# A change to a kernel

A Trainium2 kernel in raw Bass. Each change is traced through the code before it is run; then its result is given, and at the end why.

## The inputs

From the reference program:

~~~python
kernel_name = 'mk_decoder_postln_d1_seqx_r2_21c912'
~~~

The reference program's inputs, by name, type and shape:

~~~text
x: float32 [4, 2048, 512]
ctx_1024: float32 [4, 154, 512]
mask_Bx1x1xS2_ik0: int32 [4, 1, 1, 154]
L0_attn_W_qk: float32 [512, 512]
L0_attn_W_v: float32 [512, 512]
L0_attn_alibi_slope: float32 [1]
L0_xattn_Wv: float32 [512, 512]
L0_xattn_Wk: float32 [512, 512]
L0_xattn_Wq: float32 [512, 512]
L0_xattn_Wo: float32 [512, 512]
L0_ffn_Wv: float32 [512, 512]
L0_ffn_bv: float32 [512]
L0_ffn_Wg: float32 [8, 512]
L0_ffn_bg: float32 [8]
L0_ffn_Wp: float32 [8, 8, 512]
L0_ffn_alpha: float32 []
L0_ffn_g_r: float32 [8]
L0_ffn_b_r: float32 [8]
L0_ffn_g_c: float32 [8]
L0_ffn_b_c: float32 [8]
L0_ffn_W1: float32 [8, 32, 512]
L0_ffn_b1: float32 [8, 32]
L0_ffn_W2: float32 [8, 512, 32]
L0_ffn_b2: float32 [8, 512]
~~~

## The kernel

This version passes the check below. Parts that the changes do not touch are left out, as marked.

~~~python
from contextlib import ExitStack
import concourse.bass as bass
from concourse import mybir
P = 128
B, S, D = 4, 2048, 512
C = D // P
NT = S // P
CTX = 154
CREM = CTX - P
Q = 32
HEADS, DH = 16, 32
E, INNER, PV = 8, 32, 8
EPS = 1e-5
GW = E + E * PV + E * INNER
# ... lines 15 to 31 left out
    def __init__(self, engine, sem, per_pass, before=0):
        self.engine, self.sem, self.per_pass, self.n, self.before = engine, sem, per_pass, 0, before
# ... lines 34 to 37 left out
class Weight:
    def __init__(self, nc, scope, name, dram):
        rows, n = dram.shape
        self.chunks, self.dram = rows // P, dram
        self.taken = self.chunks + (name == "w2")
        shape = [P, self.chunks, n]
        self.high = scope.enter_context(nc.sbuf_tensor(f"post_{name}_hi", shape, F32R))
        with ExitStack() as first:
            self.whole = first.enter_context(nc.sbuf_tensor(f"post_{name}", shape, F32))
        self.low = scope.enter_context(nc.sbuf_tensor(f"post_{name}_lo", shape, F32R))
# ... lines 48 to 53 left out
    def take_high(self, act, c):
        act.wait_ge(self.loaded, 16)
        act.activation(self.high[:, c, :], self.whole[:, c, :], ACT.Copy).then_inc(self.high_taken, 1)
    def take_low(self, dve, c):
        dve.wait_ge(self.high_taken, c + 1)
        dve.tensor_tensor(self.low[:, c, :], self.whole[:, c, :], self.high[:, c, :].bitcast(F32),
                          ALU.subtract).then_inc(self.low_taken, 1)
    def low_rows_into_high(self, dve, c, rows):
        dve.wait_ge(self.low_taken, self.chunks)
# ... lines 63 to 69 stand in the diff
    def scored(i, k):
        last, single = NCH[i] - 1, i % 4 == 0 and i > 0
        start = 512 * k - (P if single and k == last else 0)
        end = min(512 * (k + 1) - (P if single and k == last - 1 else 0), (i + 1) * P)
        return start, end - start
    def step(name, *at, ahead=False):
        return (name, ahead, *at)
    def weighted(i, between):
        n = NCH[i]
        steps = [step("pT", i, 0)] + between[0]
        for k in range(n):
            steps += [step("pT", i, k + 1)] * (k + 1 < n) + [step("pv", i, k)]
            steps += [step("out", i)] * (k == n - 1)
            steps += between[1] if k == 0 else between[2] if k == n - 2 else []
        return steps + between[3]
# ... lines 85 to 90 stand in the diff
            steps += [step("x1", i - 2)] * (i > 1)
            splits = [step("xT", j) for j in (2 * i + LEAD, 2 * i + LEAD + 1) if j < NT]
            vs = [[step("v", 2 * i + 1)], [step("v", 2 * i + 2)]] if i < PAIRS else [[], []]
            if i == 0:
# ... lines 95 to 110 stand in the diff
             "loop": loop_steps(True), "last": loop_steps(False)}
    uses = {"tr": {kind: [s for s in plan if s[0] in ("qT", "pT")] for kind, plan in PLANS.items()},
            "mm": {kind: [s for s in plan if s[0] in ("q", "v") or (s[0] == "pv" and s[-1] == 0)]
                   for kind, plan in PLANS.items()}}
    def position(ring, kind, i, key, per=1):
        before = sum(KINDS[other] * len(uses[ring][other]) for other in list(KINDS)[:list(KINDS).index(kind)])
# ... lines 117 to 124 left out
    with ExitStack() as scope:
        def sb(name, shape, dt=F32):
            return scope.enter_context(nc.sbuf_tensor("attn_" + name, shape, dt))
        def sem(name):
# ... lines 129 to 135 stand in the diff
                return early.enter_context(nc.sbuf_tensor("ctx_" + name, shape, dt))
            ctx_sb = early_sb("ctx", [P, C, NB])
            ctx_wk = early_sb("wk", [P, C, D])
            ctx_wv = early_sb("wv", [P, C, D])
            ctx_kT = early_sb("kT_all", [P, B, C, CTX])
            ctx_vm = early_sb("vm_all", [P, B, D])
            ctx_vr = early_sb("vr_all", [P, B, C, P])
            mask_in = early_sb("mask_in", [1, B, CTX], I32)
            mask_row = early_sb("mask_row", [1, B, CTX])
# ... lines 145 to 147 left out
        v = split("v", [P, NT, D])
        wqk = split("wqk", [P, C, D])
        wv = split("wv", [P, C, D])
        bias = sb("alibi", [P, S])
        probs = [sb(f"probs{i}", [P, S]) for i in range(2)]
        pT = [split(f"pT{i}", [P, 512]) for i in range(2)]
        qT = split("qT", [P, C, P])
# ... lines 155 to 160 stand in the diff
        row_sum = sb("row_sum", [P, 2])
        inv_sum = sb("inv_sum", [P, 1])
        stats = sb("stats", [P, 6])
        moments = sb("moments", [P, 2])
        spread = sb("spread", [P, 1])
# ... lines 166 to 172 stand in the diff
        bank = scores + trp + mmp
        c_loaded = sem("c_loaded")
        c_wv_loaded = sem("c_wv_loaded")
# ... lines 176 to 195 left out
        stored = [sem(f"a_stored{i}") for i in range(2)]
# ... lines 197 to 203 left out
        s_full = sem("a_s_full")
        s_free = sem("a_s_free")
        max_ready = sem("a_max_ready")
        exp_done = sem("a_exp_done")
        pv_done = sem("a_pv_done")
        moments_ready = sem("a_moments_ready")
# ... lines 210 to 215 stand in the diff
        def iterations(engine, body):
            body("first", 0, 0)
            with engine.Fori(0, B - 1) as i:
                body("loop", i, i)
            body("last", B - 1, 0)
# ... lines 221 to 229 left out
        def _(sp):
            sp.dma_start(stage[1][:, :, 0:GW], fold["gate_wT"].rearrange("(c p) n -> p c n", p=P)).then_inc(fold_loaded, 16)
            sp.dma_start(stage[0], fold["wv"].rearrange("(c p) n -> p c n", p=P)).then_inc(fold_loaded, 16)
            sp.dma_start(fold_bv[:], fold["bv_columns"]).then_inc(fold_loaded, 16)
            sp.dma_start(fold_bg[:], fold["gate_b"]).then_inc(fold_loaded, 16)
            sp.dma_start(ctx_sb[:], ctx["ctxT"].rearrange("(c p) n -> p c n", p=P)).then_inc(c_loaded, 16)
            sp.dma_start(ctx_wk[:], ctx["wkT"].rearrange("(c p) n -> p c n", p=P)).then_inc(c_loaded, 16)
            sp.dma_start(ctx_wv[:], ctx["wvT"].rearrange("(c p) n -> p c n", p=P)).then_inc(c_wv_loaded, 16)
            sp.dma_start(mask_in[:], ctx["mask"].rearrange("(a b) n -> a b n", a=1)).then_inc(c_mask_loaded, 16)
            sp.wait_ge(fold_full, C + 1)
            sp.dma_start(stage[0], wqk_d.rearrange("(c p) n -> p c n", p=P)).then_inc(weight_in, 16)
            sp.wait_ge(weight_in, 16)
            sp.dma_start(stage[1], wvT_d.rearrange("(c p) n -> p c n", p=P)).then_inc(weight_in, 16)
            sp.dma_start(slope[:], slope_d.broadcast_to([P, 1])).then_inc(slope_in, 16)
            with sp.Fori(0, B) as b:
                for j in range(NT):
                    sp.wait_ge(xT_lo, b * NT + (FROM_ONE + max(j - 1, 0)))
                    sp.dma_start(x_in[j % 2][:], xT_tiles[bass.ds(b * NT + j, 1)].rearrange("a p n -> p (a n)")) \
                      .then_inc(x_in_full[j % 2], 16)
            sp.wait_ge(s_full, B * ROWS + FROM_ONE)
            sp.wait_ge(v_full, B * NT)
# ... lines 251 to 253 left out
        def _(pool):
            pool.memset(ctx_vr[:], 0.0).then_inc(c_preset, 1)
            pool.memset(ident[:], 0.0).then_inc(constants, 1)
# ... lines 257 to 263 left out
            pool.tensor_scalar(bias[:], bias[:], slope[:, 0:1], None, ALU.mult).then_inc(constants, 1)
# ... lines 265 to 271 left out
            pool.dma_start(fold["gate_wT_d"].rearrange("(c p) n -> p c n", p=P), folded[:]).then_inc(c_stored, 16)
            pool.dma_start(fold["gate_b_d"], fold_bg[:]).then_inc(c_stored, 16)
            pool.wait_ge(c_mask_made, 1)
            pool.dma_start(ctx["mask_d"].rearrange("(a b) n -> a b n", a=1), mask_row[:]).then_inc(c_stored, 16)
            pool.wait_ge(c_k_kept, 8)
            pool.dma_start(ctx["kT_d"].rearrange("b p n -> p b n"), ctx_kT[:].rearrange("p b c n -> p b (c n)")) \
                .then_inc(c_stored, 16)
            pool.wait_ge(c_v_kept, B)
# ... lines 280 to 291 stand in the diff
                    if i > 0:
                        pool.wait_ge(moments_ready, b * NT + i)
                        pool.tensor_tensor(spread[:], moments[:, 1:2], eps[:], ALU.add).then_inc(spread_ready, 1)
                        pool.wait_ge(spread_ready, b * NT + i)
                        pool.tensor_tensor(rstd[:], spread[:], minus_half[:], ALU.pow).then_inc(rstd_ready, 1)
                        pool.wait_ge(x1_ready, b * NT + i)
# ... lines 298 to 306 stand in the diff
            for h in range(C):
                for d in range(C):
# ... lines 309 to 326 left out
            for b in range(B):
                for part, at, n in ((0, b * CTX, P), (1, b * CTX + P, CREM)):
                    pe.wait_ge(c_k_kept, b + 4 * part + 1)
# ... lines 330 to 335 left out
            for free in (s_full, pv_done):
                pe.sem_inc(free, FROM_ONE)
            def body(kind, batch, n):
# ... lines 339 to 396 left out
        def _(act):
            for h in range(C):
                act.wait_ge(fold_full, h + 1)
                act.activation(folded[:, h, :], bank[4 + h][:, 0:GW], ACT.Copy).then_inc(fold_kept, 1)
            for c in range(C):
                for pair in range(2):
                    act.wait_ge(c_k_full, 2 * c + pair + 1)
                    act.activation(ctx_kT[:, 2 * pair:2 * pair + 2, c, :],
                                   bank[2 * c + pair][:, 0:2 * CTX].rearrange("p (b n) -> p b n", b=2),
                                   ACT.Copy).then_inc(c_k_kept, 1)
            for w, pair in enumerate((wqk, wv)):
                act.wait_ge(weight_in, 16 * (w + 1))
                act.activation(pair[0][:], stage[w], ACT.Copy).then_inc(weight_hi, 1)
            def body(kind, batch, n):
                for key in PLANS[kind]:
                    what, ahead, i, *part = key
                    b = batch + 1 if ahead else batch
                    if what == "xT":
                        act.wait_ge(x_in_full[i % 2], 16 * (b * (NT // 2) + i // 2 + 1))
                        act.wait_ge(s_full, b * ROWS + FROM_ONE)
                        act.activation(xT[0][:, :, i * P:(i + 1) * P], x_in[i % 2][:].rearrange("p (c n) -> p c n", c=C),
                                       ACT.Copy).then_inc(xT_hi, 1)
                    elif what == "v":
                        if kind == "first":
                            act.wait_ge(c_stored, 96)
                        act.wait_ge(v_full, b * NT + i + 1)
                        act.activation(v[0][:, i, :], mmp[bank_of("mm", kind, key)][:], ACT.Copy).then_inc(v_hi, 1)
                    elif what == "q":
                        act.wait_ge(q_full, b * NT + i + 1)
                        k = bank_of("mm", kind, key)
                        act.activation(q_row[:], mmp[k][:], ACT.Copy, scale=float(D) ** -0.5).then_inc(mm_free[k], 1)
                    elif what == "qT":
                        act.wait_ge(tr_full, position("tr", kind, n, key) + 1)
                        act.activation(qT[0][:], trp[bank_of("tr", kind, key)][:].rearrange("p (c n) -> p c n", c=C),
                                       ACT.Copy).then_inc(tr_hi, 1)
                    elif what == "pT":
                        k = part[0]
                        m = CUM[i] + k
                        act.wait_ge(pv_done, b * ROWS + (FROM_ONE + max(m - 1, 0)))
                        act.wait_ge(tr_full, position("tr", kind, n, key) + 1)
# ... lines 437 to 442 stand in the diff
                        act.wait_ge(max_ready, b * NT + i + 1)
                        act.activation(probs[i % 2][:, 0:(i + 1) * P], probs[i % 2][:, 0:(i + 1) * P], ACT.Exp,
                                       bias=neg_max[:, i % 2:i % 2 + 1],
                                       accum_out=row_sum[:, i % 2:i % 2 + 1]).then_inc(exp_done, 1)
            iterations(act, body)
        @block.vector
        def _(dve):
# ... lines 450 to 453 left out
            for w, pair in enumerate((wqk, wv)):
                dve.wait_ge(weight_hi, w + 1)
                dve.tensor_tensor(pair[1][:], stage[w], pair[0][:].bitcast(F32), ALU.subtract).then_inc(weight_lo, 1)
# ... lines 457 to 468 left out
            dve.wait_ge(c_v_kept, B)
            for free in (*tr_free, *mm_free, s_free):
                dve.sem_inc(free, FROM_ONE)
            def body(kind, batch, n):
# ... lines 473 to 475 left out
                for key in PLANS[kind]:
# ... lines 477 to 479 left out
                    if what == "xT":
                        dve.wait_ge(xT_hi, b * NT + i + 1)
                        dve.tensor_tensor(xT[1][:, :, i * P:(i + 1) * P],
                                          x_in[i % 2][:].rearrange("p (c n) -> p c n", c=C),
                                          xT[0][:, :, i * P:(i + 1) * P].bitcast(F32), ALU.subtract).then_inc(xT_lo, 1)
# ... lines 485 to 489 left out
                    elif what == "qT":
                        k = bank_of("tr", kind, key)
                        dve.wait_ge(tr_hi, position("tr", kind, n, key) + 1)
                        dve.tensor_tensor(qT[1][:], trp[k][:].rearrange("p (c n) -> p c n", c=C),
                                          qT[0][:].bitcast(F32), ALU.subtract).then_inc(tr_free[k], 1)
                    elif what == "pT":
# ... lines 496 to 499 left out
                        dve.tensor_tensor(pT_lo[:, 0:w], trp[k][:, 0:w], pT_hi[:, 0:w].bitcast(F32),
                                          ALU.subtract).then_inc(tr_free[k], 1)
                    elif what == "scores":
# ... lines 503 to 505 left out
                        dve.wait_ge(s_full, b * ROWS + (FROM_ONE + CUM[i] + k + 1))
# ... lines 507 to 514 left out
                    elif what == "out":
# ... lines 516 to 521 left out
                        out_of_bank(dve, "mm", kind, n, ("pv", False, i, 0))
                        chain.link(dve.bn_stats(stats[:], r[:]), b)
                        dve.sem_inc(passed, 1)
                        dve.bn_aggr(moments[:], stats[:]).then_inc(moments_ready, 1)
                    elif what == "w":
                        ready[0].take_low(dve, i)
                    elif what == "x1":
# ... lines 529 to 537 stand in the diff
    EXPS = HALF
# ... lines 539 to 556 stand in the diff
        "F": """
            ranks gate_exp yv.0 weigh hT.0 hT.1 yw.0 ye.0 yv.1 yw.1 ye.1 ys.0 hT.2 y.0 yv.2 yw.2 ye.2 ys.1 hT.3 y.1
            yv.3 yw.3 ye.3 ys.2 y.2 ys.3 y.3
# ... lines 560 to 576 stand in the diff
            for ring, names in (("tr", TRANSPOSES), ("mm", PRODUCTS), ("hi", SPLIT))}
    def before_kind(ring, kind):
        earlier = list(KINDS)[:list(KINDS).index(kind)]
        return sum(KINDS[other] * len(uses[ring][other]) for other in earlier)
    def position(ring, kind, i, key, per=1):
# ... lines 582 to 592 left out
    with ExitStack() as scope:
        def sb(name, shape, dt=F32):
            return scope.enter_context(nc.sbuf_tensor("post_" + name, shape, dt))
        def sem(name):
            return scope.enter_context(nc.semaphore("p_" + name))
        def split(name, shape):
            return sb(name + "_hi", shape, F32R), sb(name + "_lo", shape, F32R)
        gate_weight = Weight(nc, scope, "wg", wg_d)
        wq, wo, wv, w2 = (weight.pair for weight in ready)
        wg = gate_weight.pair
        whole = [ready[1], ready[2], gate_weight, ready[3]]
        kT = sb("kT", [P, C, CTX])
# ... lines 605 to 613 stand in the diff
        pT = sb("pT", [P, 5, TR])
        inv_wide = sb("inv_wide", [P, 4, 2, 4, Q])
        inverse = sb("inverse", [P, TR])
        attended = sb("attended", [P, TR])
        ones = sb("ones", [P, 1])
        oT = split("oT", [P, C, TR])
        x2 = sb("x2", [P, T, D])
        x2T = [split(f"x2T{t}", [P, C, P]) for t in range(T)]
        gate = sb("gate", [P, T, GW])
        hid = sb("hid", [P, T, HP])
        hT = [(sb(f"hT{i}_hi", [P, 3, P], F32R), sb(f"hT{i}_lo", [P, 2, P], F32R)) for i in range(2)]
        y = [sb(f"y{i}", [P, D]) for i in range(2)]
        bg = sb("bg", [P, GW])
        alpha = sb("alpha", [P, 1])
        gains = sb("gains", [P, 2, E])
        shifts = sb("shifts", [P, 2, E])
        before = sb("before", [P, E, E])
# ... lines 631 to 633 left out
        unused = sb("unused", [P, 2])
# ... lines 635 to 650 left out
        norm = sb("norm", [P, T, E])
# ... lines 652 to 666 left out
        scores = scope.enter_context(nc.psum_tensor("p_scores", [P, 4, 512], F32))
        trp = [scope.enter_context(nc.psum_tensor(f"p_trp{i}", [P, 512], F32)) for i in range(2)]
        mmp = [scope.enter_context(nc.psum_tensor(f"p_mmp{i}", [P, 512], F32)) for i in range(2)]
        small_in = sem("small_in")
        constants = sem("constants")
# ... lines 672 to 678 stand in the diff
        tr_full = sem("tr_full")
        tr_hi = sem("tr_hi")
        tr_free = [sem(f"tr_free{i}") for i in range(2)]
        mm_full = sem("mm_full")
        mm_free = [sem(f"mm_free{i}") for i in range(2)]
        q_out = sem("q_out")
        s_full = sem("s_full")
        s_kept = sem("s_kept")
        s_out = sem("s_out")
# ... lines 688 to 691 left out
        out_ready = sem("out_ready")
        oT_hi_ready = sem("oT_hi_ready")
        oT_ready = sem("oT_ready")
        x2_stats = sem("x2_stats")
        mo_a_ready = sem("mo_a_ready")
# ... lines 697 to 715 left out
        stored = [sem(f"stored{i}") for i in range(2)]
# ... lines 717 to 720 left out
        def high_taken(engine, kind, i, *key):
            engine.wait_ge(tr_hi, position("hi", kind, i, key) + 1)
# ... lines 723 to 725 left out
        def iterations(engine, body):
            body("Q", 0, None, None, None, 0)
            body("QAW", 1, 0, None, None, 0)
            body("QAM", 2, 1, 0, None, 0)
            with engine.Fori(0, G - 3) as i:
                body("QAMF", i + 3, i + 2, i + 1, i, i)
            body("AMF", None, G - 1, G - 2, G - 3, 0)
            body("MF", None, None, G - 1, G - 2, 0)
            body("F", None, None, None, G - 1, 0)
        @block.sync
        def _(sp):
            def load_small():
                for t, src in ((bg, bg_d), (alpha, alpha_d)):
# ... lines 739 to 746 stand in the diff
            def load_keys(g):
                b = g // (NT // T)
                sp.dma_start(mask_row[:], mask_d[bass.ds(b, 1)].broadcast_to([P, CTX])).then_inc(keys_in, 16)
                sp.dma_start(kT[:].rearrange("p c n -> p (c n)"),
                             kT_d[bass.ds(b, 1)].rearrange("a p n -> p (a n)")).then_inc(keys_in, 16)
            def load_values(g):
                b = g // (NT // T)
# ... lines 754 to 793 stand in the diff
            pool.memset(hid[:], 0.0).then_inc(constants, 1)
            pool.memset(minus_half[:], -0.5).then_inc(constants, 1)
# ... lines 796 to 807 left out
            pool.wait_ge(ready[2].loaded, 16)
            for c in range(C):
                square_part = ready[2].whole[:, c, c * P:(c + 1) * P]
                pool.tensor_tensor(square_part, square_part, ident[:], ALU.add).then_inc(identity_added, 1)
            def body(kind, q, a, m, f, i):
                for what, *at in PLANS[kind]:
                    t = at[0] if at else 0
                    if what == "norm":
                        g = q if t == 0 else a
                        k = t % 2
                        pool.wait_ge(inv_ready, g * NH + t + 1)
# ... lines 819 to 826 left out
                    elif what == "oT":
                        pool.wait_ge(oT_hi_ready, a * C + t + 1)
                        pool.tensor_tensor(oT[1][:, t, :], attended[:], oT[0][:, t, :].bitcast(F32), ALU.subtract) \
                            .then_inc(oT_ready, 1)
# ... lines 831 to 843 left out
                    elif what == "ga":
                        pool.wait_ge(norm2_ready, m * T + t + 1)
                        pool.tensor_tensor(norm[:, t, :], norm2[:, t, :], plus_half[:], ALU.pow).then_inc(norm_ready, 1)
                    elif what == "wa":
                        pool.wait_ge(mo_a_ready, m * T + t + 1)
# ... lines 849 to 862 left out
            for k, free in enumerate(stored):
                pool.dma_start(unused[:, k:k + 1], alpha_d.broadcast_to([P, 1])).then_inc(free, 16)
            iterations(pool, body)
            for k in range(2):
                pool.wait_ge(stored[k], 16 * G * T // 2 + 16)
        @block.tensor
        def _(pe):
            pe.wait_ge(constants, 12)
            def body(kind, q, a, m, f, i):
# ... lines 872 to 879 left out
                def tr_out(*key):
                    k, n = bank_use("tr", kind, i, *key)
                    pe.wait_ge(tr_free[k], n + 1)
                def turn(src, chunks, *key):
                    out = tr_bank(*key)
                    for c in range(chunks):
                        last = pe.transpose(out[:, c * P:(c + 1) * P], src[:, c * P:(c + 1) * P], ident[:])
                    last.then_inc(tr_full, 1)
                for weight in {"Q": ready[:1], "QAM": [ready[1], gate_weight], "QAMF": ready[2:]}.get(kind, ()):
# ... lines 889 to 906 stand in the diff
                        c, pair = divmod(at, 2)
                        if at == 0:
                            pe.wait_ge(keys_in, 32 * (g + 1))
                        if pair == 0:
                            pe.wait_ge(q_out, g * C + c + 1)
                        pe.wait_ge(s_out, g * NH + at)
                        for t2 in range(2):
                            t = 2 * pair + t2
                            for r in range(4):
                                rows = slice(32 * r, 32 * r + 32)
# ... lines 917 to 919 left out
                        last.then_inc(s_full, 1)
                    elif what == "pT":
                        k = part[0]
                        if k < 2:
                            pe.wait_ge(exp_done, a * (EXPS * NH) + EXPS * at + 4 * (k + 1))
                        else:
                            pe.wait_ge(probs_ready, a * NH + at + 1)
# ... lines 927 to 935 left out
                    elif what == "inv":
                        pe.wait_ge(inv_spread, a * NH + 2 * at + 2)
# ... lines 938 to 942 left out
                    elif what == "pv":
                        if at == 0:
                            pe.wait_ge(values_in, 32 * (a + 1))
                        turned = dict(bank_use("tr", kind, i, "pT", 2 * at + 1, k) for k in range(3))
# ... lines 947 to 990 left out
        def _(act):
            act.wait_ge(small_in, 64)
            act.activation(alpha[:], alpha[:], ACT.Tanh, scale=0.5).then_inc(alpha_tanh, 1)
            def body(kind, q, a, m, f, i):
                def high(out, chunks, *key):
                    k, n = use("tr", kind, i, *key)
                    act.wait_ge(tr_full, n + 1)
                    act.activation(out, trp[k][:, 0:chunks * P].rearrange("p (c n) -> p c n", c=chunks),
                                   ACT.Copy).then_inc(tr_hi, 1)
# ... lines 1000 to 1003 left out
                for what, *numbers in PLANS[kind]:
                    at, *part = numbers or (0,)
                    if what == "pT":
# ... lines 1007 to 1009 left out
                        if part[0] < 2:
                            t = 2 * pair + part[0]
                            act.activation(pT[:, 0:4, t * P:(t + 1) * P],
                                           trp[k][:].rearrange("p (r n) -> p r n", r=4), ACT.Copy).then_inc(tr_free[k], 1)
# ... lines 1014 to 1016 left out
                    elif what == "inv":
                        k, u = use("tr", kind, i, what, at)
                        act.wait_ge(tr_full, u + 1)
                        act.activation(inverse[:], trp[k][:], ACT.Copy).then_inc(tr_free[k], 1)
                    elif what == "exps":
                        g = q if at < 2 else a
                        act.wait_ge(s_out, g * NH + at + 1)
# ... lines 1024 to 1028 left out
                    elif what == "oT":
                        act.wait_ge(out_ready, a * C + at + 1)
                        act.activation(oT[0][:, at, :], attended[:], ACT.Copy).then_inc(oT_hi_ready, 1)
                    elif what == "x2":
                        act.wait_ge(offset_a_ready, m * T + at + 1)
                        act.activation(x2[:, at, :], x2[:, at, :], ACT.Identity, bias=offset_a[:, at:at + 1],
                                       scale=rstd_a[:, at:at + 1]).then_inc(x2_ready, 1)
                    elif what == "x2T":
# ... lines 1037 to 1044 stand in the diff
                        product_out(act, kind, i, "xq", at)
                        act.sem_inc(q_out, 1)
                    elif what == "ye":
                        k, bank = mm_ready("yv", at)
                        act.wait_ge(stored[at % 2], 16 * (f * (T // 2) + at // 2) + 16)
                        act.activation(y[at % 2][:], bank[:], ACT.Copy).then_inc(mm_free[k], 1)
                        product_out(act, kind, i, "yv", at)
# ... lines 1052 to 1067 left out
        def _(dve):
            dve.wait_ge(alpha_tanh, 1)
            dve.wait_ge(constants, 12)
            dve.tensor_scalar(alpha[:], alpha[:], 1.0, 0.5, ALU.add, ALU.mult).then_inc(tables, 1)
            dve.wait_ge(tables, 1)
            for t in (gains, shifts):
                dve.tensor_scalar(t[:, 1, :], t[:, 1, :], alpha[:, 0:1], None, ALU.mult).then_inc(tables, 1)
            dve.wait_ge(tables, 3)
            def body(kind, q, a, m, f, i):
                chain_m = Chain(dve, chain_m_sem, T + 7)
                chain_f = Chain(dve, chain_f_sem, 10 + 8 + T)
                def low(out, hi, chunks, what, at):
                    k, _ = use("tr", kind, i, what, at)
                    high_taken(dve, kind, i, what, at)
                    dve.tensor_tensor(out, trp[k][:, 0:chunks * P].rearrange("p (c n) -> p c n", c=chunks),
                                      hi.bitcast(F32), ALU.subtract).then_inc(tr_free[k], 1)
# ... lines 1084 to 1120 left out
                def gate_out(t):
# ... lines 1122 to 1124 left out
                    pv = gate[:, t, E:E + E * PV]
# ... lines 1126 to 1194 left out
                for what, *numbers in PLANS[kind]:
# ... lines 1196 to 1217 left out
                    elif what == "silu":
                        activate_hidden()
                    elif what == "weigh":
                        weigh_hidden()
                    elif what == "hT":
                        low(hT[at % 2][1][:], hT[at % 2][0][:, 0:2, :], 2, what, at)
                    elif what == "ys":
# ... lines 1225 to 1232 stand in the diff
                    assert chain_f.n == chain_f.per_pass, chain_f.n
            dve.sem_inc(x2_ready, FROM_ONE)
            iterations(dve, body)
def build(nc, a):
    def scratch(name, shape, dt=F32):
        return nc.dram_tensor(name, shape, dt, kind="Internal").ap()
    kT = scratch("ctx_kT", [B, P, C * CTX])
    vm = scratch("ctx_vm", [B, P, D])
# ... lines 1241 to 1246 stand in the diff
           "kT_d": kT, "vm_d": vm, "vr_d": vr, "mask_d": mask}
    with ExitStack() as scope:
        ident = scope.enter_context(nc.sbuf_tensor("ident", [P, P], F32))
        with ExitStack() as first:
            xT = [first.enter_context(nc.sbuf_tensor(f"attn_xT_{part}", [P, C, S], F32R)) for part in ("hi", "lo")]
        ready = [Weight(nc, scope, name, a[key]) for name, key in
# ... lines 1253 to 1260 stand in the diff
    from concourse.bass_utils import run_bass_kernel_spmd
    g = {k: np.asarray(v) for k, v in inputs.items()}
    f = {k[len("L0_ffn_"):]: v for k, v in g.items() if k.startswith("L0_ffn_")}
    x = g["x"].reshape(B * NT, P, D)
    experts = E * INNER
    arrays = {
        "x_rows": x,
        "xT_tiles": x.reshape(B * NT, P, C, P).transpose(0, 3, 2, 1).reshape(B * NT, P, D),
# ... lines 1269 to 1298 left out
~~~

## The check

Each version is built for the chip and then run in the instruction-level simulator with its race detector on. The run must end, and the outputs must be finite and agree with the reference within bounds. A version can fail by a data race, a semaphore race, a deadlock, NaN or inf, wrong values, a read of memory that it has not written, or a refusal by the build. The simulator fills memory that was never written with NaN and refuses most reads of bytes that still belong to an earlier tile.

## Change 1, to the kernel above

~~~diff
--- before.py
+++ after.py
@@ -63,7 +63,7 @@
         dve.tensor_copy(self.high[rows, c, :], self.low[rows, c, :].bitcast(F32)).then_inc(self.low_taken, 1)
     def wait_split(self, pe):
         pe.wait_ge(self.low_taken, self.taken)
-def attention_part(nc, xT, rest, ident, ready, ctx, fold, x_rows, xT_tiles, wqk_d, wvT_d, slope_d, x1_d):
+def attention_part(nc, xT, rest, ident, ready, ctx, fold, x_rows, xT_tiles, wqk_d, wvT_d, slope_d, x1_d, x1T_d):
     NCH = [(i + 4) // 4 for i in range(NT)]
     CUM = [sum(NCH[:i]) for i in range(NT + 1)]
     ROWS = CUM[NT]
@@ -85,6 +85,12 @@
     LEAD = 3
     PAIRS = (NT - 2) // 2
     def loop_steps(more):
+        def turn(i):
+            return [step("xt", i)] * (i >= 0)
+        def high(i):
+            return [step("xh", i)] * (i >= 0)
+        def low(i):
+            return [step("xl", i)] * (i >= 0)
         steps = []
         for i in range(NT):
             steps += [step("scores", i, k) for k in range(NCH[i])]
@@ -95,16 +101,19 @@
                 steps += [step("exps", 0), *splits, step("q", 1), *vs[0], step("qT", 1), *vs[1]]
             elif i < NT - 1:
                 turned = [*vs[0], step("qT", i + 1)]
-                steps += weighted(i - 1, ([step("exps", i), *splits, step("q", i + 1)], turned, [], vs[1]))
+                steps += weighted(i - 1, ([step("exps", i), *splits, step("q", i + 1), *turn(i - 2)],
+                                          [*turned, *high(i - 2)], [], [*vs[1], *low(i - 2)]))
             else:
                 ahead = [[step("xT", j, ahead=True)] if more else [] for j in range(LEAD)]
-                steps += weighted(i - 1, ([step("exps", i), step("v", i), *ahead[0]], ahead[1], ahead[2], []))
+                steps += weighted(i - 1, ([step("exps", i), step("v", i), *ahead[0], *turn(i - 2)],
+                                          [*ahead[1], *high(i - 2)], [*ahead[2], *low(i - 2)], []))
         if more:
             between = [[step(name, 0, ahead=True)] for name in ("q", "qT", "v")] + [[]]
         else:
             between = [[], [step("w", 0)], [step("w", 1)], [step("w", 2), step("w", 3)]]
-        between[1].insert(0, step("x1", NT - 2))
-        between[3].insert(0, step("x1", NT - 1))
+        between[1] = [step("x1", NT - 2), *turn(NT - 2), *between[1]]
+        between[2] = [*high(NT - 2), *between[2], *low(NT - 2)]
+        between[3] = [step("x1", NT - 1), *turn(NT - 1), *between[3], *high(NT - 1), *low(NT - 1)]
         return steps + weighted(NT - 1, between)
     KINDS = {"first": 1, "loop": B - 1, "last": 1}
     PLANS = {"first": [step("xT", j) for j in range(LEAD)] + [step("q", 0), step("v", 0), step("qT", 0)],
@@ -129,7 +138,8 @@
             return scope.enter_context(nc.semaphore(name))
         def split(name, shape):
             return sb(name + "_hi", shape, F32R), sb(name + "_lo", shape, F32R)
-        sb("rest_of_xT", [P, rest])
+        x1t = sb("x1t", [P, 4, C, Q])
+        sb("rest_of_xT", [P, rest - D])
         NB = B * CTX
         with ExitStack() as early:
             def early_sb(name, shape, dt=F32):
@@ -155,6 +165,7 @@
         q_row = sb("q_row", [P, D])
         x_in = [sb(f"x_in{i}", [P, D]) for i in range(2)]
         res = [sb(f"res{i}", [P, D]) for i in range(2)]
+        x1T_out = [split(f"x1T{i}", [P, 4, C, Q]) for i in range(2)]
         slope = sb("slope", [P, 1])
         chunk_max = sb("chunk_max", [P, 4])
         neg_max = sb("neg_max", [P, 2])
@@ -166,7 +177,7 @@
         rstd = sb("rstd", [P, 1])
         minus_half = sb("minus_half", [P, 1])
         eps = sb("eps", [P, 1])
-        unused = sb("unused", [P, 2])
+        unused = sb("unused", [P, 4])
         scores = [scope.enter_context(nc.psum_tensor(f"scores{i}", [P, 512], F32)) for i in range(4)]
         trp = [scope.enter_context(nc.psum_tensor(f"a_trp{i}", [P, 512], F32)) for i in range(2)]
         mmp = [scope.enter_context(nc.psum_tensor(f"a_mmp{i}", [P, 512], F32)) for i in range(2)]
@@ -210,6 +221,10 @@
         spread_ready = sem("a_spread_ready")
         rstd_ready = sem("a_rstd_ready")
         x1_ready = sem("a_x1_ready")
+        x1t_ready = sem("a_x1t_ready")
+        x1T_hi_ready = sem("a_x1T_hi_ready")
+        x1T_ready = sem("a_x1T_ready")
+        x1T_stored = [sem(f"a_x1T_stored{i}") for i in range(2)]
         chain_sem = sem("a_chain")
         passed = sem("a_passed")
         block = scope.enter_context(nc.Block())
@@ -280,12 +295,14 @@
             pool.dma_start(ctx["vm_d"].rearrange("b p n -> p b n"), ctx_vm[:]).then_inc(c_stored, 16)
             pool.dma_start(ctx["vr_d"].rearrange("b p n -> p b n"), ctx_vr[:].rearrange("p b c n -> p b (c n)")) \
                 .then_inc(c_stored, 16)
-            for k, free in enumerate(stored):
+            for k, free in enumerate((*stored, *x1T_stored)):
                 pool.dma_start(unused[:, k:k + 1], slope_d.broadcast_to([P, 1])).then_inc(free, 16)
             with pool.Fori(0, B) as b:
                 for i in range(NT + 1):
                     if i < NT:
                         pool.wait_ge(stored[i % 2], 16 * (b * (NT // 2) + i // 2) + 16)
+                        if i > 1:
+                            pool.wait_ge(x1t_ready, b * NT + i - 1)
                         pool.sem_inc(passed, 1)
                         pool.dma_start(res[i % 2][:], x_rows[bass.ds(b * NT + i, 1)].rearrange("a p n -> p (a n)")) \
                             .then_inc(res_full[i % 2], 16)
@@ -298,9 +315,16 @@
                         pool.sem_inc(passed, 1)
                         pool.dma_start(x1_d[bass.ds(b * NT + i - 1, 1)].rearrange("a p n -> p (a n)"),
                                        res[(i - 1) % 2][:]).then_inc(stored[(i - 1) % 2], 16)
+                    for j in [i - 2] * (i > 1) + [i - 1] * (i == NT):
+                        pool.wait_ge(x1T_ready, b * NT + j + 1)
+                        for part in range(2):
+                            pool.dma_start(x1T_d[part][bass.ds(b * NT + j, 1)].rearrange("t j p n -> p (t j) n"),
+                                           x1T_out[j % 2][part][:].rearrange("p j c n -> p j (c n)")) \
+                                .then_inc(x1T_stored[j % 2], 16)
             pool.wait_ge(c_stored, 96)
             for k in range(2):
                 pool.wait_ge(stored[k], 16 * B * NT // 2 + 16)
+                pool.wait_ge(x1T_stored[k], 32 * B * NT // 2 + 16)
         @block.tensor
         def _(pe):
             pe.wait_ge(fold_loaded, 64)
@@ -437,6 +461,10 @@
                         w = min(512, (i + 1) * P - k * 512)
                         act.activation(pT[m % 2][0][:, 0:w], trp[bank_of("tr", kind, key)][:, 0:w], ACT.Copy) \
                            .then_inc(tr_hi, 1)
+                    elif what == "xh":
+                        act.wait_ge(x1T_stored[i % 2], 32 * (b * (NT // 2) + i // 2) + 16)
+                        act.wait_ge(x1t_ready, b * NT + i + 1)
+                        act.activation(x1T_out[i % 2][0][:], x1t[:], ACT.Copy).then_inc(x1T_hi_ready, 1)
                     elif what == "w":
                         ready[0].take_high(act, i)
                     elif what == "exps":
@@ -529,9 +557,17 @@
                         dve.wait_ge(rstd_ready, b * NT + i + 1)
                         dve.tensor_scalar(r[:], r[:], moments[:, 0:1], rstd[:, 0:1],
                                           ALU.subtract, ALU.mult).then_inc(x1_ready, 1)
+                    elif what == "xt":
+                        dve.wait_ge(x1_ready, b * NT + i + 1)
+                        dve.transpose(x1t[:].rearrange("p j c n -> p c j n"),
+                                      r[:].rearrange("p (c j n) -> p c j n", c=C, j=4)).then_inc(x1t_ready, 1)
+                    elif what == "xl":
+                        dve.wait_ge(x1T_hi_ready, b * NT + i + 1)
+                        dve.tensor_tensor(x1T_out[i % 2][1][:], x1t[:], x1T_out[i % 2][0][:].bitcast(F32),
+                                          ALU.subtract).then_inc(x1T_ready, 1)
                 assert chain.n in (0, chain.per_pass)
             iterations(dve, body)
-def post_part(nc, ident, ready, wg_d, x1_d, kT_d, vm_d, vr_d, mask_d, bg_d, alpha_d, gain_d, shift_d, out_d):
+def post_part(nc, ident, ready, wg_d, x1_d, x1T_d, kT_d, vm_d, vr_d, mask_d, bg_d, alpha_d, gain_d, shift_d, out_d):
     T = 4
     G = B * NT // T
     NH = 2 * C
@@ -539,18 +575,18 @@
     TR = T * P
     KINDS = {"Q": 1, "QAW": 1, "QAM": 1, "QAMF": G - 3, "AMF": 1, "MF": 1, "F": 1}
     SCHEDULE = """
-        pT.0.0 pT.0.1 xq.3 norm.1 qe.3 ranks pT.0.2 scores.2 x1T.0 wo.0 gate_exp exps.2.0 wa.0 wo.1 exps.2.1 wa.1 split.0
-        pT.1.0 pT.1.1 wo.2 norm.2 weigh x1T.1 pT.1.2 x2.0 scores.3 x1T.2 wa.2 wo.3 x2.1 exps.3.0 inv.0 pv.0 wa.3 exps.3.1 om.0 oT.0
-        pT.2.0 pT.2.1 yv.0 norm.3 hT.0 pT.2.2 x2.2 scores.4 x1T.3 yw.0 ye.0 xq.0 x2.3 exps.4.0 qe.0 exps.4.1 split.1
-        pT.3.0 pT.3.1 yv.1 norm.4 ys.0 hT.1 pT.3.2 scores.5 x2T.0 yw.1 ye.1 y.0 inv.1 pv.1 exps.5.0 exps.5.1 om.1 oT.1
-        pT.4.0 pT.4.1 yv.2 norm.5 ys.1 hT.2 pT.4.2 scores.6 x2T.1 yw.2 ye.2 y.1 gate.0 exps.6.0 ga.0 exps.6.1
-        pT.5.0 pT.5.1 yv.3 norm.6 ys.2 hT.3 pT.5.2 scores.7 x2T.2 yw.3 ye.3 y.2 inv.2 pv.2 exps.7.0 exps.7.1 om.2 oT.2 split.2
-        pT.6.0 pT.6.1 gate.1 norm.7 ys.3 x2T.3 ga.1 pT.6.2 scores.0 xq.1 qe.1 y.3 gate.2 exps.0.0 ga.2 exps.0.1 split.3
-        pT.7.0 pT.7.1 gate.3 norm.0 ga.3 pT.7.2 scores.1 tanh xq.2 moments exps.1.0 silu qe.2 inv.3 pv.3 exps.1.1 om.3 oT.3
+        pT.0.0 pT.0.1 xq.3 norm.1 qe.3 ranks pT.0.2 scores.2 values wo.0 gate_exp exps.2.0 wa.0 wo.1 exps.2.1 wa.1 split.0
+        pT.1.0 pT.1.1 wo.2 norm.2 res.0 weigh pT.1.2 rows x2.0 scores.3 wa.2 wo.3 x2.1 exps.3.0 inv.0 pv.0 wa.3 exps.3.1 om.0 oT.0
+        pT.2.0 pT.2.1 yv.0 norm.3 res.1 hT.0 pT.2.2 x2.2 scores.4 yw.0 ye.0 x2T.0 x2.3 exps.4.0 gate.0 exps.4.1 ga.0 split.1
+        pT.3.0 pT.3.1 yv.1 norm.4 res.2 ys.0 hT.1 pT.3.2 scores.5 yw.1 ye.1 x2T.1 y.0 inv.1 pv.1 exps.5.0 exps.5.1 om.1 oT.1
+        pT.4.0 pT.4.1 yv.2 norm.5 res.3 ys.1 hT.2 pT.4.2 scores.6 yw.2 ye.2 x2T.2 y.1 gate.1 exps.6.0 ga.1 exps.6.1
+        pT.5.0 pT.5.1 yv.3 norm.6 ys.2 hT.3 pT.5.2 scores.7 yw.3 ye.3 x2T.3 y.2 inv.2 pv.2 exps.7.0 xq.0 exps.7.1 om.2 oT.2 qe.0 split.2
+        pT.6.0 pT.6.1 keys gate.2 norm.7 ys.3 ga.2 pT.6.2 scores.0 xq.1 qe.1 y.3 gate.3 exps.0.0 ga.3 exps.0.1 split.3
+        pT.7.0 pT.7.1 norm.0 tanh pT.7.2 scores.1 xq.2 moments exps.1.0 silu qe.2 inv.3 pv.3 exps.1.1 om.3 oT.3
     """
     LAST = {
         "MF": """
-            wo.0 wa.0 wo.1 ranks wa.1 gate_exp x2.0 wo.2 wa.2 x2.1 wo.3 wa.3 x2.2 weigh x2.3 yv.0 hT.0 yw.0 ye.0 x2T.0 yv.1 ys.0
+            wo.0 wa.0 res.0 wo.1 ranks wa.1 res.1 gate_exp x2.0 wo.2 wa.2 x2.1 wo.3 wa.3 x2.2 weigh x2.3 yv.0 hT.0 yw.0 ye.0 x2T.0 yv.1 ys.0
             hT.1 yw.1 ye.1 y.0 gate.0 ga.0 x2T.1 ys.1 yv.2 hT.2 yw.2 ye.2 y.1 gate.1 ga.1 x2T.2 ys.2 yv.3 hT.3 yw.3 ye.3 y.2
             gate.2 ga.2 x2T.3 ys.3 y.3 gate.3 ga.3 moments tanh silu
         """,
@@ -560,17 +596,17 @@
         """,
     }
     STAGE = {step: stage for stage, steps in {
-        "Q": "x1T xq.0 xq.1 xq.2 qe.0 qe.1 qe.2 scores.0 scores.1 exps.0.0 exps.0.1 exps.1.0 exps.1.1 norm.0",
-        "A": "xq.3 qe.3 scores exps norm pT inv pv om oT",
-        "M": "wo wa x2 x2T gate ga tanh silu moments",
+        "Q": "xq.0 xq.1 xq.2 qe.0 qe.1 qe.2 scores.0 scores.1 exps.0.0 exps.0.1 exps.1.0 exps.1.1 norm.0",
+        "A": "xq.3 qe.3 scores exps norm pT inv pv om oT values keys rows",
+        "M": "wo wa res x2 x2T gate ga tanh silu moments",
         "F": "ranks gate_exp weigh hT yv yw ye ys y",
         "W": "split"}.items() for step in steps.split()}
     def plan(kind):
         steps = [step for step in LAST.get(kind, SCHEDULE).split()
                  if STAGE[step if step in STAGE else step.split(".")[0]] in kind]
         return [(name, *map(int, at)) for name, *at in (step.split(".") for step in steps)]
-    TRANSPOSES = ("x1T", "pT", "x2T", "hT", "inv")
-    SPLIT = ("x1T", "x2T", "hT")
+    TRANSPOSES = ("pT", "x2T", "hT", "inv")
+    SPLIT = ("x2T", "hT")
     PRODUCTS = ("xq", "pv", "wo", "gate", "yv")
     PLANS = {kind: plan(kind) for kind in KINDS}
     uses = {ring: {kind: [s for s in plan if s[0] in names] for kind, plan in PLANS.items()}
@@ -605,9 +641,8 @@
         vm = sb("vm", [P, D])
         vr = sb("vr", [P, C, P])
         mask_row = sb("mask_row", [P, CTX])
-        x1 = sb("x1", [P, T, D])
         x1_res = [sb(f"x1_res{i}", [P, D]) for i in range(2)]
-        x1T = split("x1T", [P, C, TR])
+        x1T = split("x1T", [P, T * 4, C, Q])
         qT = sb("qT", [P, C, TR])
         probs = [sb(f"probs{i}", [P, HALF, CTX]) for i in range(2)]
         probs_end = [sb(f"probs_end{i}", [P, HALF, 32]) for i in range(2)]
@@ -672,7 +707,7 @@
         identity_added = sem("identity_added")
         tables = sem("tables")
         alpha_tanh = sem("alpha_tanh")
-        x1_in = sem("x1_in")
+        x1T_in = sem("x1T_in")
         x1_res_in = [sem(f"x1_res_in{i}") for i in range(2)]
         keys_in = sem("keys_in")
         values_in = sem("values_in")
@@ -739,8 +774,12 @@
                     sp.dma_start(t[:], src.broadcast_to([P, src.shape[-1]])).then_inc(small_in, 16)
                 for t, src in ((gains, gain_d), (shifts, shift_d)):
                     sp.dma_start(t[:].rearrange("p a e -> p (a e)"), src.broadcast_to([P, 2 * E])).then_inc(small_in, 16)
-            def load_x1(g):
-                sp.dma_start(x1[:], x1_d[bass.ds(g * T, T)].rearrange("t p n -> p t n")).then_inc(x1_in, 16)
+            def load_x1T(g):
+                for part in range(2):
+                    tiles = x1T_d[part][bass.ds(g * T, T)].rearrange("t j (a k) n -> j k t a n", a=4)
+                    for j in range(4):
+                        sp.dma_start(x1T[part][Q * j:Q * j + Q].rearrange("k (t a) c n -> k t a (c n)", t=T), tiles[j]) \
+                          .then_inc(x1T_in, 16)
             def load_residual(g, t):
                 sp.dma_start(x1_res[t % 2][:], x1_d[bass.ds(g * T + t, 1)].rearrange("a p n -> p (a n)")) \
                   .then_inc(x1_res_in[t % 2], 16)
@@ -754,40 +793,32 @@
                 sp.dma_start(vm[:], vm_d[bass.ds(b, 1)].rearrange("a p n -> p (a n)")).then_inc(values_in, 16)
                 sp.dma_start(vr[:].rearrange("p c n -> p (c n)"), vr_d[bass.ds(b, 1)].rearrange("a p n -> p (a n)")) \
                   .then_inc(values_in, 16)
-            def body(a, first=False, more=2):
-                if not first:
-                    for t in range(T):
-                        sp.wait_ge(mo_a_ready, (a - 1) * T + t + 1)
-                        if t < 2:
-                            load_residual(a - 1, t + 2)
-                        else:
-                            load_residual(a, t - 2)
-                if more > 0:
-                    sp.wait_ge(s_out, a * NH + NH)
-                    load_keys(a + 1)
-                if more > 1:
-                    sp.wait_ge(s_full, a * NH + NH + 1)
-                    load_x1(a + 2)
-                if more > 0:
-                    sp.wait_ge(oT_ready, a * C + C)
-                    load_values(a + 1)
-            load_x1(0)
+            def body(kind, q, a, m, f, i):
+                for what, *numbers in PLANS[kind]:
+                    at = numbers[0] if numbers else 0
+                    if what == "res":
+                        sp.wait_ge(mo_a_ready, m * T + at + 1)
+                        if at < 2:
+                            load_residual(m, at + 2)
+                        elif a is not None:
+                            load_residual(a, at - 2)
+                    elif what == "keys" and q is not None:
+                        sp.wait_ge(s_out, a * NH + NH)
+                        load_keys(q)
+                    elif what == "rows" and q is not None:
+                        sp.wait_ge(q_out, q * C)
+                        load_x1T(q)
+                    elif what == "values" and kind != "QAW":
+                        sp.wait_ge(out_ready, a * C)
+                        load_values(a)
+            load_x1T(0)
             load_keys(0)
             load_small()
             load_values(0)
             gate_weight.load(sp)
-            sp.wait_ge(s_full, 1)
-            load_x1(1)
             load_residual(0, 0)
             load_residual(0, 1)
-            body(0, first=True)
-            with sp.Fori(0, G - 3) as i:
-                body(i + 1)
-            body(G - 2, more=1)
-            body(G - 1, more=0)
-            for t in range(T - 2):
-                sp.wait_ge(mo_a_ready, (G - 1) * T + t + 1)
-                load_residual(G - 1, t + 2)
+            iterations(sp, body)
         @block.gpsimd
         def _(pool):
             pool.memset(before[:], 1.0).then_inc(constants, 1)
@@ -889,18 +920,13 @@
                     weight.wait_split(pe)
                 for what, *numbers in PLANS[kind]:
                     at, *part = numbers or (0,)
-                    if what == "x1T":
+                    if what == "xq":
                         if at == 0:
-                            pe.wait_ge(x1_in, 16 * (q + 1))
-                        turn(x1[:, at, :], C, what, at)
-                    elif what == "xq":
-                        if at == 0:
-                            tr_out("x1T", T - 2)
-                            tr_out("x1T", T - 1)
+                            pe.wait_ge(x1T_in, 128 * (q + 1))
                         out = mm_bank(what, at)
                         for c in range(C):
                             last = product(pe, out[:], [h[:, c, at * P:(at + 1) * P] for h in wq],
-                                           [h[:, c, :] for h in x1T], c == 0, c == C - 1)
+                                           [h[:, :, c, :] for h in x1T], c == 0, c == C - 1)
                         last.then_inc(mm_full, 1)
                     elif what == "scores":
                         g = q if at < 2 else a
@@ -1037,8 +1063,6 @@
                         high(x2T[at][0][:], C, what, at)
                     elif what == "hT":
                         high(hT[at % 2][0][:], 3, what, at)
-                    elif what == "x1T":
-                        high(x1T[0][:, :, at * P:(at + 1) * P], C, what, at)
                     elif what == "qe":
                         k, bank = mm_ready("xq", at)
                         act.activation(qT[:, at, :], bank[:], ACT.Copy).then_inc(mm_free[k], 1)
@@ -1225,8 +1249,6 @@
                         mixture_moments(at)
                     elif what == "y":
                         finish_y(at)
-                    elif what == "x1T":
-                        low(x1T[1][:, :, at * P:(at + 1) * P], x1T[0][:, :, at * P:(at + 1) * P], C, what, at)
                 if m is not None:
                     assert chain_m.n == chain_m.per_pass, chain_m.n
                 if f is not None:
@@ -1241,6 +1263,7 @@
     vr = scratch("ctx_vr", [B, P, C * P])
     mask = scratch("ctx_mask", [B, CTX])
     x1 = scratch("x1", [B * NT, P, D])
+    x1T = [scratch(f"x1T_{part}", [B * NT, 4, P, P], F32R) for part in ("hi", "lo")]
     fold = {"wv": a["ffn_wv"], "gate_wT": a["gate_wT"], "bv_columns": a["ffn_bv_columns"], "gate_b": a["gate_b"],
             "gate_wT_d": scratch("folded_wT", [D, GW]), "gate_b_d": scratch("folded_b", [1, GW])}
     ctx = {"ctxT": a["ctxT"], "wkT": a["xattn_wkT"], "wvT": a["xattn_wvT"], "mask": a["mask"],
@@ -1253,8 +1276,8 @@
                  (("wq", "xattn_wqT"), ("wo", "xattn_woT"), ("wv", "ffn_wvT"), ("w2", "w2T"))]
         rest = 2 * C * S - sum(2 * weight.chunks * D for weight in ready)
         attention_part(nc, xT, rest, ident, ready, ctx, fold, a["x_rows"], a["xT_tiles"], a["attn_wqk"], a["attn_wvT"],
-                       a["slope"], x1)
-        post_part(nc, ident, ready, fold["gate_wT_d"], x1, kT, vm, vr, mask, fold["gate_b_d"], a["alpha"], a["gains"], a["shifts"], a["out"])
+                       a["slope"], x1, x1T)
+        post_part(nc, ident, ready, fold["gate_wT_d"], x1, x1T, kT, vm, vr, mask, fold["gate_b_d"], a["alpha"], a["gains"], a["shifts"], a["out"])
 def kernel(**inputs):
     import numpy as np
     import concourse.bacc as bacc
~~~

### Trace

1. The diff in order.
- The signature gains `x1T_d`, and `loop_steps` gains steps `xt`, `xh`, `xl` per tile.
- `x1t` [P,4,C,Q] (512 floats per partition) is allocated before the spacer, which shrinks from `rest` to `rest - D`.
- `x1T_out` adds two hi/lo pairs; `unused` grows to 4 columns; semaphores `x1t_ready`, `x1T_hi_ready`, `x1T_ready`, `x1T_stored` are new.
- Pool primes four "stored" semaphores, waits for `x1t_ready` before reloading `res`, and stores `x1T_out`.
- ACT gains `xh`; DVE gains `xt` (transpose) and `xl`.
- The post part drops `x1` and the PE transposes `x1T`, reorders SCHEDULE, reshapes `x1T` to [P,16,C,Q], and loads it by eight DMAs on `x1T_in`.
- SP's `body` follows PLANS. `build` makes the DRAM pair `x1T`.

2. Layout of the transposed tile. DVE transposes 32x32 blocks (the Trainium skill's VectorE page says it does only such blocks). With partition 32a+k', `x1t[32a+k, j, c, n]` = r[32a+n, c*128+32j+k]. The load takes `x1T_d[...].rearrange("t j (a k) n -> j k t a n", a=4)` into partitions 32j+k, index (t a), so `x1T[32j+k, 4t+a, c, n]` is feature 128c+32j+k of token 128t+32a+n. `h[:, :, c, :]` is [P,16,32], 512 columns in token order. The layout is right.

3. Counting on `x1T_in`. Two parts by four j give 8 DMAs of 16, which is 128 per group; PE waits `128 * (q + 1)`. Group q is loaded only after `q_out >= q * C`, so after `xq.3` of group q-1, and group q-1's `xq.0` waited for its full count. No two groups share the count in flight. Closed.

4. `x1T_stored`: 16 from priming, then 32 per use of a slot. `xh` of tile i waits `32 * (b * 8 + i // 2) + 16`: tile 0 needs 16, tile 2 needs 48, tile 15 of batch 3 needs 32*31+16 = 1008. The end waits 32*32+16 = 1040. Consistent.

5. Can Pool block? At i=2 it waits `x1t_ready >= 1`, given by `xt` 0, which DVE runs in row 2 after `x1` 0. That needs `rstd_ready` 1, made at Pool's i=1. At i=NT, tiles 14 and 15 are both awaited before the next batch reloads `res[0]`. No cycle appears in these lines.

6. Reuse of `x1t`. DVE's `xl` waits for `x1T_hi_ready`, then the next `xt` follows on DVE, so ACT's read of `x1t` is over before it is rewritten by `xt`. As a private buffer it would be safe.

7. Is `x1t` private memory? In `build`, `xT` is allocated inside `first`, which closes before `ready = [Weight(...)]` is allocated. The Weights therefore take xT's addresses, and SP's printed `sp.wait_ge(s_full, B * ROWS + FROM_ONE)` and `v_full` waits stand after the batch loop, where that memory becomes free. Each Weight keeps hi and lo, `2 * weight.chunks * D` floats. `rest = 2 * C * S - sum(...)` is what remains of xT, and `sb("rest_of_xT", [P, rest])` existed to keep other attention buffers off it. Now `x1t` is allocated first, so it occupies the first 512 floats of that remainder: xT bytes.

8. Which xT bytes? xT is 16384 floats, lo from 8192. The row count of `w2T` is left out. With 14 chunks in all, rest is 2048 and `x1t` is at 14336, lo offset 6144: chunk 3, tokens 0 to 511, tiles 0 to 3. With 15 chunks (`hT` hi has three chunks), rest is 1024 and `x1t` is at 15360, lo offset 7168: chunk 3, tokens 1024 to 1535, tiles 8 to 11. Both lie in `xT[1]`, which DVE fills at every tile by `xT[1][:, :, i * P:(i + 1) * P]`.

9. Are those bytes live when `xt` runs? `xt` starts at row 2 of every batch and goes on to tile 15. Row i's scores need key tiles 0 to i, so tiles 0 to 3, or 8 to 11, are wanted until row 15. Nothing rewrites them within the batch after their split. In both cases live low parts are overwritten with attention rows of order one; those are not small corrections, so the scores would be wrong as well.

10. Is every overlapping access ordered?
- Scores may be: DVE's `qT` for row i+1 follows `xt(i - 2)`, and that `tr_free`/low part presumably gates PE's next scores, although PE's lines are left out.
- 15-chunk case: row 4 has `weighted(3, ...)` with n=1. DVE does `pT 3 0`, the splits, `xt(2)`, then its `v(9)`. PE does `pv 3 0`, then `v(9)`, which reads tile 9 of xT, tokens 1152 to 1279, inside `x1t`. Its split was done in row 3. The mm ring order is q(5), pv(3,0), v(9), so with two banks v(9) reuses q(5)'s bank, which ACT frees by `then_inc(mm_free[k], 1)`. Nothing in the printed lines makes that PE read wait for DVE's `xt(2)`.
- 14-chunk case: row 15 has `[*ahead[1], *high(i - 2)]`. ACT does the hi half of the next batch's tile 1, then `xh(13)`, reading all of `x1t`. DVE, once `xT_hi` arrives, writes tile 1's lo half, tokens 128 to 255 of `xT[1]`, inside `x1t`. DVE's wait is only `xT_hi`, which precedes `xh`; `xh` waits for `x1T_stored` and `x1t_ready`, and neither needs that DVE write. Read and write are unordered.

11. Remaining places. SBUF: `x1T_out` adds 8 KiB per partition; the total cannot be formed because buffers are left out. The post part loses `x1` (8 KiB). `dve.transpose` on F32 with four-dimensional views reads and writes SBUF; whether the builder takes those views is not shown by the Trainium skill. The DMA from `x1T_out` into F32R scratch keeps the same dtype, so there is no cast.

12. Weighing. The decisive fault is `x1t` carved out of live xT. It corrupts low parts on every schedule, and under either chunk count it also gives an unordered pair of accesses to the same SBUF bytes on different engines. The race detector meets that before outputs are compared, so a data race is forecast, with wrong values next.

Verdict before the run: it fails with a data race (chance of passing: 5 in 100).

### Result

The version was refused by the build.

~~~text
ValueError: only gpsimd can initiate dmas that cast (dtypes that differ, or float32r to float32r), but attempted to cast in_=AP(tensor=DRamTensorHandle(name='x1T_hi', shape=VecI64([64, 4, 128, 128]), dtype=dt.float32r, base_partition=0, manual_sbuf_range=None, manual_base_name=None, donated_from=None), offset=0, ap=[[128, 32], [65536, 4], [4096, 4], [1, 128]], const_val=None, runtime_checks=(), dep_tracking_offset=None) to out=AP(tensor=SBTensorHandle(name='post_x1T_hi', shape=VecI64([128, 16, 4, 32]), dtype=dt.float32r, base_partition=0, manual_sbuf_range=None, manual_base_name=None, donated_from=None), offset=0, ap=[[2048, 32], [512, 4], [128, 4], [1, 128]], const_val=None, runtime_checks=(), dep_tracking_offset=None)
  line 1280, in build: post_part(nc, ident, ready, fold["gate_wT_d"], x1, x1T, kT, vm, vr, mask, fold["gate_b_d"], a["alpha"], a["gains"], a["shifts"], a["out"])
  line 770, in post_part: @block.sync
  line 814, in _: load_x1T(0)
  line 781, in load_x1T: sp.dma_start(x1T[part][Q * j:Q * j + Q].rearrange("k (t a) c n -> k t a (c n)", t=T), tiles[j]) \
~~~

## Trying a fix

The message refuses `load_x1T(0)`: the first source, `x1T_hi` of shape [64, 4, 128, 128], and the destination `post_x1T_hi` of shape [128, 16, 4, 32] are both float32r. The Trainium skill's DMA page says a float32r destination always casts, and only GpSimd may issue that. The added `sp.dma_start(x1T[part]...)` is the fault; all eight loads share it, and `rows` repeats it. Moving them to Pool keeps float32r typing for the matmuls; the Pool stores already comply. The order stays `q_out >= q * C`, load, then 128 on `x1T_in`. Steps 7 to 10 of the trace also hold: `x1t` occupies live `xT` bytes. The full spacer must return, and the transpose can use the output's low half, once its slot is stored.

~~~diff
--- before.py
+++ after.py
@@ -139,6 +139,5 @@
         def split(name, shape):
             return sb(name + "_hi", shape, F32R), sb(name + "_lo", shape, F32R)
-        x1t = sb("x1t", [P, 4, C, Q])
-        sb("rest_of_xT", [P, rest - D])
+        sb("rest_of_xT", [P, rest])
         NB = B * CTX
         with ExitStack() as early:
@@ -465,5 +464,6 @@
                         act.wait_ge(x1T_stored[i % 2], 32 * (b * (NT // 2) + i // 2) + 16)
                         act.wait_ge(x1t_ready, b * NT + i + 1)
-                        act.activation(x1T_out[i % 2][0][:], x1t[:], ACT.Copy).then_inc(x1T_hi_ready, 1)
+                        act.activation(x1T_out[i % 2][0][:], x1T_out[i % 2][1][:].bitcast(F32),
+                                       ACT.Copy).then_inc(x1T_hi_ready, 1)
                     elif what == "w":
                         ready[0].take_high(act, i)
@@ -559,11 +559,12 @@
                                           ALU.subtract, ALU.mult).then_inc(x1_ready, 1)
                     elif what == "xt":
+                        dve.wait_ge(x1T_stored[i % 2], 32 * (b * (NT // 2) + i // 2) + 16)
                         dve.wait_ge(x1_ready, b * NT + i + 1)
-                        dve.transpose(x1t[:].rearrange("p j c n -> p c j n"),
+                        dve.transpose(x1T_out[i % 2][1][:].bitcast(F32).rearrange("p j c n -> p c j n"),
                                       r[:].rearrange("p (c j n) -> p c j n", c=C, j=4)).then_inc(x1t_ready, 1)
                     elif what == "xl":
                         dve.wait_ge(x1T_hi_ready, b * NT + i + 1)
-                        dve.tensor_tensor(x1T_out[i % 2][1][:], x1t[:], x1T_out[i % 2][0][:].bitcast(F32),
-                                          ALU.subtract).then_inc(x1T_ready, 1)
+                        dve.tensor_tensor(x1T_out[i % 2][1][:], x1T_out[i % 2][1][:].bitcast(F32),
+                                          x1T_out[i % 2][0][:].bitcast(F32), ALU.subtract).then_inc(x1T_ready, 1)
                 assert chain.n in (0, chain.per_pass)
             iterations(dve, body)
@@ -775,10 +776,4 @@
                 for t, src in ((gains, gain_d), (shifts, shift_d)):
                     sp.dma_start(t[:].rearrange("p a e -> p (a e)"), src.broadcast_to([P, 2 * E])).then_inc(small_in, 16)
-            def load_x1T(g):
-                for part in range(2):
-                    tiles = x1T_d[part][bass.ds(g * T, T)].rearrange("t j (a k) n -> j k t a n", a=4)
-                    for j in range(4):
-                        sp.dma_start(x1T[part][Q * j:Q * j + Q].rearrange("k (t a) c n -> k t a (c n)", t=T), tiles[j]) \
-                          .then_inc(x1T_in, 16)
             def load_residual(g, t):
                 sp.dma_start(x1_res[t % 2][:], x1_d[bass.ds(g * T + t, 1)].rearrange("a p n -> p (a n)")) \
@@ -806,11 +801,7 @@
                         sp.wait_ge(s_out, a * NH + NH)
                         load_keys(q)
-                    elif what == "rows" and q is not None:
-                        sp.wait_ge(q_out, q * C)
-                        load_x1T(q)
                     elif what == "values" and kind != "QAW":
                         sp.wait_ge(out_ready, a * C)
                         load_values(a)
-            load_x1T(0)
             load_keys(0)
             load_small()
@@ -841,8 +832,18 @@
                 square_part = ready[2].whole[:, c, c * P:(c + 1) * P]
                 pool.tensor_tensor(square_part, square_part, ident[:], ALU.add).then_inc(identity_added, 1)
+            def load_x1T(g):
+                for part in range(2):
+                    tiles = x1T_d[part][bass.ds(g * T, T)].rearrange("t j (a k) n -> j k t a n", a=4)
+                    for j in range(4):
+                        pool.dma_start(x1T[part][Q * j:Q * j + Q].rearrange("k (t a) c n -> k t a (c n)", t=T), tiles[j]) \
+                            .then_inc(x1T_in, 16)
             def body(kind, q, a, m, f, i):
                 for what, *at in PLANS[kind]:
                     t = at[0] if at else 0
-                    if what == "norm":
+                    if what == "rows":
+                        if q is not None:
+                            pool.wait_ge(q_out, q * C)
+                            load_x1T(q)
+                    elif what == "norm":
                         g = q if t == 0 else a
                         k = t % 2
@@ -894,4 +895,5 @@
             for k, free in enumerate(stored):
                 pool.dma_start(unused[:, k:k + 1], alpha_d.broadcast_to([P, 1])).then_inc(free, 16)
+            load_x1T(0)
             iterations(pool, body)
             for k in range(2):
~~~

Pool may issue the casting loads, and `x1T_in` still gains 128 per group. `qe.3` precedes `rows`, so the new Pool wait should not close a cycle. The low half replaces `x1t` without adding memory, and `xt` takes over the wait that protects the slot from pending stores. Risks are the dynamic load on Pool, the transpose into a bitcast view, and faults in the reordered schedule that the refusal hid. A pass is somewhat more likely than not. Chance of passing: 66 in 100.

The patched version was refused by the build.

~~~text
ValueError: Unable to balance aps with more than 3 dims for APs post_x1T_hi and x1T_hi with shapes [32, 16, 1, 128] and [32, 4, 4, 128]; aps [[2048, 32], [128, 16], [1, 1], [1, 128]] and [[128, 32], [65536, 4], [4096, 4], [1, 128]]
  line 1282, in build: post_part(nc, ident, ready, fold["gate_wT_d"], x1, x1T, kT, vm, vr, mask, fold["gate_b_d"], a["alpha"], a["gains"], a["shifts"], a["out"])
  line 813, in post_part: @block.gpsimd
  line 897, in _: load_x1T(0)
  line 838, in load_x1T: pool.dma_start(x1T[part][Q * j:Q * j + Q].rearrange("k (t a) c n -> k t a (c n)", t=T), tiles[j]) \
~~~

### A second try, on top of the first

The casting refusal is gone. The run stops at the same load, now on Pool, on a fault the cast refusal hid: the attempted pair cannot be balanced in 3 dimensions. The source's steps are 128 for `k`, 65536 for `t`, 4096 for `a` and 1 for the row. Merging `t` with `a` would need a step of 4 * 4096 = 16384, but each tile holds four `j` planes, so its step is 65536. The first patch kept the change's `"t j (a k) n -> j k t a n"` load, so it fell short. A repair must take `t` out of one DMA: each then has `k`, `a` and 128 elements. Two parts, four `j` and four `t` give 32 DMAs, and 32 * 16 = 512 per group for PE. Regrouping the DRAM tensor would also alter the accepted stores.

~~~diff
--- before.py
+++ after.py
@@ -834,8 +834,9 @@
             def load_x1T(g):
                 for part in range(2):
-                    tiles = x1T_d[part][bass.ds(g * T, T)].rearrange("t j (a k) n -> j k t a n", a=4)
+                    tiles = x1T_d[part][bass.ds(g * T, T)].rearrange("t j (a k) n -> j t k a n", a=4)
                     for j in range(4):
-                        pool.dma_start(x1T[part][Q * j:Q * j + Q].rearrange("k (t a) c n -> k t a (c n)", t=T), tiles[j]) \
-                            .then_inc(x1T_in, 16)
+                        for t in range(T):
+                            pool.dma_start(x1T[part][Q * j:Q * j + Q, 4 * t:4 * t + 4].rearrange("k a c n -> k a (c n)"),
+                                           tiles[j][t]).then_inc(x1T_in, 16)
             def body(kind, q, a, m, f, i):
                 for what, *at in PLANS[kind]:
@@ -925,5 +926,5 @@
                     if what == "xq":
                         if at == 0:
-                            pe.wait_ge(x1T_in, 128 * (q + 1))
+                            pe.wait_ge(x1T_in, 512 * (q + 1))
                         out = mm_bank(what, at)
                         for c in range(C):
~~~

Each transfer is now 32 partitions by four rows of 128 elements on both sides, which fits three dimensions. With 16 groups the count ends at 16 * 512 = 8192, and PE waits for whole groups. The bytes and their layout are unchanged. The risks are the four-fold number of Pool DMAs, the moving-operand view `h[:, :, c, :]`, and the reordered schedule, none of which has yet run. Chance of passing: 66 in 100.

The patched version passed the check.

The run confirms that Pool may issue these loads, and that 32 three-dimensional transfers with a wait for 512 agree; the patched version was not run on a chip. It cures the refusals. The second try said that a repair must take `t` out of one DMA; taking `a` out instead would also have left three dimensions on both sides. Removing `x1t` was not tested alone, and step 10's orders rest partly on left-out lines. SP gives up these loads, a group takes 32 DMAs instead of eight, and `xt` now waits earlier for the slot's stores.

## Why change 1 failed

The deciding rule is on the Trainium skill's DMA page: a float32r source is read as float32, so a float32r destination casts even when both names agree. Before the change, SP copied F32 `x1_d` into F32 `x1`, and ACT and DVE made the F32R halves from the transposes, so that load did not cast. The second rule is the builder's: after merging, a pair must fit three dimensions.

On a chip. The build refuses this version, so no program exists and nothing reaches a chip.

The trace in hindsight. Step 11 went wrong: "The DMA from `x1T_out` into F32R scratch keeps the same dtype, so there is no cast." It took equal names for no cast. That store is allowed because Pool starts it. Steps 2 and 3 checked the layout and count of the SP load, but no step asked its dtypes or how many dimensions were left after merging. The F32R in `scratch(...)`, the F32R in `split`, `sp.dma_start` and the `rearrange` were all printed.

Step 12 ranked a race detector's finding first, though a refused build never reaches the detector.

Steps 7 to 9 remain sound as arithmetic under either chunk count: `x1t` stands ahead of the spacer over live bytes of `xT[1]`. No run showed that fault or the races of step 10. The patched version has no `x1t` and restores the full spacer, so its pass does not test them.

To carry over. When a change adds DMAs, check the dtype of both sides and the issuing engine of each: a float32r destination counts as a cast even from a float32r source, so GpSimd has to issue it. Then merge the dimensions of both sides by their steps and count what is left.
